# A change to a kernel

A Trainium2 kernel in Tile for eight cores. Each change is traced through the code before it is run; then its result is given, and at the end why.

## The inputs

From the reference program:

~~~python
kernel_name = 'mk_flamingo_gated_d1_seqx_r4_421739'
~~~

The reference program's inputs, by name, type and shape, before any split over the cores:

~~~text
x: bfloat16 [2, 1024, 256]
ctx_1024: bfloat16 [2, 77, 256]
fside_BxS2_0: bfloat16 [2, 77]
g_xattn: bfloat16 [1]
g_ffn: bfloat16 [1]
L0_xattn_Wq: bfloat16 [256, 1024]
L0_xattn_Wk: bfloat16 [256, 1024]
L0_xattn_Wv: bfloat16 [256, 1024]
L0_xattn_Wo: bfloat16 [1024, 256]
L0_ffn_wr: bfloat16 [256, 8]
L0_ffn_br: bfloat16 [8]
L0_ffn_w1: bfloat16 [8, 256, 1024]
L0_ffn_b1: bfloat16 [8, 1024]
L0_ffn_w2: bfloat16 [8, 1024, 256]
L0_ffn_b2: bfloat16 [8, 256]
~~~

## The kernel

This version passes the check below.

~~~python
from contextlib import ExitStack
import concourse.bass as bass
from concourse import mybir
from concourse.libnrt import CoreAddress, get_dma_mask_from_physical
from concourse.masks import make_identity
from concourse.replica_groups import logical_to_physical_core_id
F32 = mybir.dt.float32
BF = mybir.dt.bfloat16
I32 = mybir.dt.int32
F16 = mybir.dt.float16
U32 = mybir.dt.uint32
ALU = mybir.AluOpType
ACT = mybir.ActivationFunctionType
AX = mybir.AxisListType
EPS = 1e-5
def input_shard_spec():
    return {
        "x": ("core_a", ("core_b", "hbm"), None),
        "ctx_1024": ("core_a", None, None),
        "fside_BxS2_0": ("core_a", None),
        "L0_xattn_Wv": (None, ("core_b", "hbm")),
    }
def kernel(tc, ins, outs):
    nc = tc.nc
    x = ins["x"][0]
    ctx = ins["ctx_1024"][0]
    S = 77
    with tc.sbuf_pool(name="sb", bufs=1) as sb, tc.psum_pool(name="ps", bufs=8) as ps, tc.manual_schedule():
        uid = [0]
        def T(shape, dt, name):
            return sb.tile(shape, dt, name=name)
        zz = T([128, 256], BF, "zz")
        def PB(dt=F32, warm=0):
            uid[0] += 1
            p = ps.tile([128, 512 if dt == F32 else 1024], dt, name=f"ps{uid[0]}", tag="ps")
            o = p[:].bitcast(F32) if dt == BF else p[:]
            for _ in range(warm):
                nc.tensor.matmul(o[:, 0:256], lhsT=zz[:, 0:128], rhs=zz[:], start=True, stop=True)
            return p
        def fill(n):
            PB(F32, n)
        xb = T([128, 2, 256], BF, "xb")
        cb = T([S, 256], BF, "cb")
        Wq = T([128, 2, 1024], BF, "Wq")
        Wk = T([128, 2, 1024], BF, "Wk")
        Wv = T([128, 2, 256], BF, "Wv")
        Wo = T([128, 8, 256], BF, "Wo")
        W1 = T([128, 8, 2, 1024], BF, "W1")
        W2K = [(0, 6), (6, 7), (7, 8)]
        W2 = [T([128, 8, k1 - k0, 256], BF, f"W2{k0}") for k0, k1 in W2K]
        wr = T([128, 2, 8], BF, "wr")
        br = T([128, 8], F32, "br")
        row = T([1, 96], BF, "row")
        b1 = T([8, 1024], BF, "b1")
        b2 = T([8, 256], BF, "b2")
        wkv = ins["L0_xattn_Wk"].rearrange("(k p) f -> p k f", p=128)
        wqv = ins["L0_xattn_Wq"].rearrange("(k p) f -> p k f", p=128)
        nc.sync.dma_start(out=xb[:], in_=x.rearrange("(t p) f -> p t f", p=128))
        nc.scalar.dma_start(out=Wk[:, :, 0:512], in_=wkv[:, :, 0:512])
        nc.sync.dma_start(out=cb[:], in_=ctx)
        nc.scalar.dma_start(out=Wq[:, :, 0:512], in_=wqv[:, :, 0:512])
        nc.sync.dma_start(out=Wk[:, :, 512:1024], in_=wkv[:, :, 512:1024])
        nc.sync.dma_start(out=Wq[:, :, 512:1024], in_=wqv[:, :, 512:1024])
        nc.scalar.preload_act_table(ACT.Exp)
        nc.sync.dma_start(out=row[:, 16:16 + S], in_=ins["fside_BxS2_0"][:, :])
        nc.sync.dma_start(out=Wv[:], in_=ins["L0_xattn_Wv"].rearrange("(k p) f -> p k f", p=128))
        nc.sync.dma_start(out=Wo[:], in_=ins["L0_xattn_Wo"].rearrange("(j p) f -> p j f", p=128))
        small = [
            [(wr[:], ins["L0_ffn_wr"].rearrange("(p k) e -> p k e", k=2))],
            [(row[:, 0:1], ins["g_xattn"][None, :]), (row[:, 1:2], ins["g_ffn"][None, :])],
            [(row[:, 2:10], ins["L0_ffn_br"][None, :])],
            [(b1[:], ins["L0_ffn_b1"][:, :])],
            [(b2[:], ins["L0_ffn_b2"][:, :])],
        ]
        def load_w1(e, hold=None, k0=0, k1=2):
            if hold:
                hold(out=W1[0:1, e, k0, 0:2], in_=zz[0:1, 0:2])
            nc.sync.dma_start(out=W1[:, e, k0:k1], in_=ins["L0_ffn_w1"][e].rearrange("(k p) f -> p k f", p=128)[:, k0:k1])
            for dst, src in small[e] if k1 == 2 and e < len(small) else []:
                nc.sync.dma_start(out=dst, in_=src)
        w2v = ins["L0_ffn_w2"].rearrange("e (k p) h -> p e k h", p=128)
        def load_w2():
            for e in range(8):
                nc.sync.dma_start(out=W2[0][:, e], in_=w2v[:, e, 0:6])
            for k, e0, e1 in ((6, 0, 4), (7, 0, 4), (6, 4, 8), (7, 4, 6), (7, 6, 8)):
                nc.sync.dma_start(out=W2[k - 5][:, e0:e1, 0], in_=w2v[:, e0:e1, k])
        pieces = [(i, h) for i in range(2) for h in range(2)]
        every = [T([64, 7, 256], BF, f"every{i}{h}") for i, h in pieces]
        nc.vector.memset(zz[:], 0.0)
        ident = T([128, 128], BF, "ident")
        make_identity(nc, ident[:])
        mhalf = T([128, 2], F32, "mhalf")
        nc.vector.memset(mhalf[:], -0.5)
        nmx = [T([128, 128], BF, f"nmx{i}") for i in range(2)]
        for t in nmx:
            nc.vector.memset(t[:], 0.0)
        vm = T([S, 4, 65], BF, "vm")
        nc.vector.memset(vm[:, :, 64:65], 1.0)
        vall = T([S, 4, 4, 65], BF, "vall")
        ones = T([128, 128], BF, "ones")
        nc.vector.memset(ones[:], 1.0)
        selb = T([128, 8 * S], BF, "selb")
        nc.vector.memset(selb[:], 0.0)
        sel = selb[:].rearrange("p (h s) -> p h s", s=S)
        nc.gpsimd.memset(every[0][:].bitcast(F32), 0.0)
        nc.gpsimd.memset(every[1][:].bitcast(F32), 0.0)
        nc.gpsimd.memset(every[3][:, 4:7].bitcast(F32), 0.0)
        nc.vector.memset(every[2][:], 0.0)
        nc.vector.memset(every[3][:, 0:4], 0.0)
        mv1 = [T([128, 2], F32, f"mv1{i}") for i in range(2)]
        st1 = [T([128, 6], F32, f"st1{i}") for i in range(2)]
        rs1 = [T([128, 1], F32, f"rs1{i}") for i in range(2)]
        ve1 = [T([128, 1], F32, f"ve1{i}") for i in range(2)]
        for i in range(2):
            nc.vector.bn_stats(out=st1[i][:], in_=xb[:, i])
            nc.vector.bn_aggr(out=mv1[i][:], in_=st1[i][:])
            nc.vector.tensor_scalar(out=ve1[i][:], in0=mv1[i][:, 1:2], scalar1=EPS, scalar2=None, op0=ALU.add)
            nc.gpsimd.tensor_tensor(out=rs1[i][:], in0=ve1[i][:], in1=mhalf[:, 0:1], op=ALU.pow)
            if i == 0:
                stack = ExitStack()
                cc = stack.enter_context(tc.collective(replica_groups=[list(range(8))], shared_outs=[vall[:]] + [t[:] for t in every], sems=5))
        for s in range(2):
            v = sel[64 * s:64 * s + 64]
            nc.gpsimd.affine_select(out=v, in_=v, pattern=[[-1, 8], [0, S]], compare_op=ALU.not_equal, fill=1.0, base=0, channel_multiplier=1)
        triU = T([128, 128], BF, "triU")
        iota = T([128, 8, 64], F16, "iota")
        iota8 = T([128, 8], F32, "iota8")
        base = T([128, 2, 8], BF, "base")
        iotaO = T([128, 64], F16, "iotaO")
        thr = T([128, 3, 8], F32, "thr")
        sid = T([128, 5], F32, "sid")
        identh = T([128, 128], F16, "identh")
        identf = T([128, 128], F32, "identf")
        wrf = T([128, 2, 8], F32, "wrf")
        def later():
            nc.gpsimd.memset(triU[:], 1.0)
            nc.gpsimd.affine_select(out=triU[:], in_=triU[:], pattern=[[1, 128]], compare_op=ALU.is_gt, fill=0.0, base=0, channel_multiplier=-1)
            nc.gpsimd.iota(iota[:], [[256, 8], [1, 64]], base=0, channel_multiplier=0, allow_small_or_imprecise_dtypes=True)
            nc.gpsimd.iota(iota8[:], [[1, 8]], base=0, channel_multiplier=0, allow_small_or_imprecise_dtypes=True)
            nc.gpsimd.iota(base[:], [[0, 2], [2, 8]], base=0, channel_multiplier=0, allow_small_or_imprecise_dtypes=True)
            nc.gpsimd.iota(iotaO[:], [[1, 64]], base=64, channel_multiplier=0, allow_small_or_imprecise_dtypes=True)
            nc.gpsimd.iota(thr[:], [[64, 3], [0, 8]], base=64, channel_multiplier=0, allow_small_or_imprecise_dtypes=True)
            nc.gpsimd.iota(sid[:, 0:4], [[512, 4]], base=0, channel_multiplier=1, allow_small_or_imprecise_dtypes=True)
            nc.gpsimd.iota(sid[:, 4:5], [[0, 1]], base=64, channel_multiplier=1, allow_small_or_imprecise_dtypes=True)
            nc.gpsimd.tensor_scalar(out=sid[64:128, 0:4], in0=sid[64:128, 0:4], scalar1=192.0, scalar2=None, op0=ALU.add)
            nc.gpsimd.tensor_scalar(out=sid[64:128, 4:5], in0=sid[64:128, 4:5], scalar1=-64.0, scalar2=None, op0=ALU.add)
            nc.gpsimd.tensor_copy(out=identh[:], in_=ident[:])
            nc.gpsimd.tensor_copy(out=identf[:], in_=ident[:])
            nc.gpsimd.tensor_copy(out=wrf[:], in_=wr[:])
        xn = [T([128, 256], BF, f"xn{i}") for i in range(2)]
        xnT = [T([128, 2, 128], BF, f"xnT{i}") for i in range(2)]
        cT = T([128, 2, S], BF, "cT")
        qT = {(i, a): T([128, 4, 128], BF, f"qT{i}{a}") for i in range(2) for a in range(2)}
        kT = [T([128, 4, S], BF, f"kT{b}") for b in range(2)]
        indf = T([S, 1], F32, "indf")
        tg = T([128, 2], F32, "tg")
        pc = PB(BF, 14)
        for k in range(2):
            nc.tensor.transpose(pc[:, k * 80:k * 80 + S], cb[:, k * 128:(k + 1) * 128], ident[0:S, 0:S])
        nc.scalar.copy(out=cT[:], in_=pc[:, 0:160].rearrange("p (k s) -> p k s", k=2)[:, :, 0:S])
        def ln1(i):
            nc.vector.tensor_scalar(out=xn[i][:], in0=xb[:, i], scalar1=mv1[i][:, 0:1], scalar2=rs1[i][:], op0=ALU.subtract, op1=ALU.mult)
            px = PB(BF)
            for k in range(2):
                nc.tensor.transpose(px[:, k * 128:k * 128 + 128], xn[i][:, k * 128:(k + 1) * 128], ident[:])
            nc.vector.tensor_copy(out=xnT[i][:], in_=px[:, 0:256].rearrange("p (k t) -> p k t", k=2))
        def kproj(b):
            p = PB()
            for j in range(4):
                for k in range(2):
                    nc.tensor.matmul(p[:, j * S:j * S + S], lhsT=Wk[:, k, (4 * b + j) * 128:(4 * b + j + 1) * 128], rhs=cT[:, k, :], start=(k == 0), stop=(k == 1))
            nc.scalar.copy(out=kT[b][:].rearrange("p j s -> p (j s)"), in_=p[:, 0:4 * S])
        def qproj(i, a):
            p = PB()
            for j in range(4):
                for k in range(2):
                    nc.tensor.matmul(p[:, j * 128:j * 128 + 128], lhsT=Wq[:, k, (4 * a + j) * 128:(4 * a + j + 1) * 128], rhs=xnT[i][:, k, :], start=(k == 0), stop=(k == 1))
            nc.scalar.copy(out=qT[i, a][:].rearrange("p j t -> p (j t)"), in_=p[:])
        def vproj():
            pi = PB()
            nc.tensor.matmul(pi[0:S, 0:1], lhsT=row[:, 16:16 + S], rhs=ones[0:1, 0:1], start=True, stop=True)
            p = PB()
            for k in range(2):
                nc.tensor.matmul(p[0:S, 0:256], lhsT=cT[:, k, :], rhs=Wv[:, k, :], start=(k == 0), stop=(k == 1))
            nc.scalar.copy(out=indf[:], in_=pi[0:S, 0:1])
            nc.scalar.activation(vm[:, :, 0:64], p[0:S, 0:256].rearrange("p (h d) -> p h d", d=64), ACT.Copy, scale=indf[:])
            for arm in tc.SwitchCoreId([mybir.EngineType.Pool], n=128):
                q = arm.logical % 4
                total = 0
                for r in range(4):
                    peer = logical_to_physical_core_id(arm.logical - q + r)
                    to = CoreAddress.from_physical(peer)
                    cc.remote_dma(vall[:, q], vm[:], remote_sem=cc.sems[4], pid=to.pnc, routing_id=to.rid, dma_engine_mask=get_dma_mask_from_physical(arm.pa.phys, peer))
                    total += bin(get_dma_mask_from_physical(peer, arm.pa.phys)).count("1")
                cc.wait_inc(cc.sems[4], total, acquire=[vall[:]])
            later()
        def q_of(i, a, jj, s):
            return qT[i, a][64 * s:64 * s + 64, jj, :]
        def k_of(a, jj, s):
            return kT[a][64 * s:64 * s + 64, jj, :]
        nmT = [T([128, 128], BF, f"nmT{i}") for i in range(2)]
        def rowmax(i, a, w=0):
            p = [PB(), PB(F32, w)]
            for jj in range(4):
                for s in range(2):
                    nc.tensor.matmul(p[s][:, jj * S:jj * S + S], lhsT=q_of(i, a, jj, s), rhs=k_of(a, jj, s), start=True, stop=True)
            for s in range(2):
                nc.vector.tensor_reduce(out=nmx[i][:, 64 * s + 4 * a:64 * s + 4 * a + 4], in_=p[s][:, 0:4 * S].rearrange("p (j s) -> p j s", s=S), axis=AX.X, op=ALU.max, negate=True)
        def nmt(i, w=0):
            pt = PB(BF, w)
            nc.tensor.transpose(pt[:, 0:128], nmx[i][:], ident[:])
            nc.scalar.copy(out=nmT[i][:], in_=pt[:, 0:128])
        pT = {(i, a, s): T([S, 4, 128], BF, f"pT{i}{a}{s}") for i in range(2) for a in range(2) for s in range(2)}
        psc = {}
        def score(i, a, w=0):
            psc[i, a] = p = [PB(), PB(F32, w)]
            for jj in range(4):
                for s in range(2):
                    nc.tensor.matmul(p[s][0:S, jj * 128:jj * 128 + 128], lhsT=k_of(a, jj, s), rhs=q_of(i, a, jj, s), start=(jj == 0), stop=False)
        def expo(i, a):
            p = psc[i, a]
            for jj in range(4):
                for s in range(2):
                    r = slice(64 * s, 64 * s + 64)
                    nc.tensor.matmul(p[s][0:S, jj * 128:jj * 128 + 128], lhsT=sel[r, 4 * a + jj, :], rhs=nmT[i][r, :], start=False, stop=(jj == 3))
            for s in range(2):
                nc.scalar.activation(pT[i, a, s][:].rearrange("p j t -> p (j t)"), p[s][0:S], ACT.Exp, scale=0.125)
        cx = {(i, a): T([128, 4, 2, 64], BF, f"cx{i}{a}") for i in range(2) for a in range(2)}
        rc = {(i, a, s): T([128, 4], F32, f"rc{i}{a}{s}") for i in range(2) for a in range(2) for s in range(2)}
        cxT = {(i, a): [T([128, 4, 128], BF, f"cxT{i}{a}")] for i in range(2) for a in range(2)}
        cxT[1, 1] = [T([128, 2, 128], BF, f"cxT11{m}") for m in range(2)]
        x2 = [T([128, 256], F32, f"x2{i}") for i in range(2)]
        def pv(i, a):
            p = [PB(), PB()]
            for s in range(2):
                for jj in range(4):
                    nc.tensor.matmul(p[s][:, jj * 65:jj * 65 + 65], lhsT=pT[i, a, s][:, jj, :], rhs=vall[:, 2 * a + jj // 2, 2 * (jj % 2) + s, :], start=True, stop=True)
            v = [p[s][:, 0:260].rearrange("p (h d) -> p h d", d=65) for s in range(2)]
            for s in range(2):
                nc.vector.reciprocal(out=rc[i, a, s][:], in_=v[s][:, :, 64])
            for s in range(2):
                nc.vector.tensor_tensor(out=cx[i, a][:, :, s, :], in0=v[s][:, :, 0:64], in1=rc[i, a, s][:, :, None].to_broadcast([128, 4, 64]), op=ALU.mult)
        def cxt(i, a):
            n = len(cxT[i, a])
            for m, t in enumerate(cxT[i, a]):
                pt = PB(BF)
                for j in range(4 // n):
                    nc.tensor.transpose(pt[:, j * 128:(j + 1) * 128], cx[i, a][:, 4 // n * m + j].rearrange("p s d -> p (s d)"), ident[:])
                copy = nc.vector.tensor_copy if m or i + a == 0 else nc.scalar.copy
                copy(out=t[:].rearrange("p j t -> p (j t)"), in_=pt[:, 0:512 // n])
        def pair(shape, dt, name):
            return [T(shape, dt, f"{name}{i}") for i in range(2)]
        mv, st, rs, ve = T([128, 2, 2], F32, "mv"), pair([128, 6], F32, "st"), T([128, 2], F32, "rs"), T([128, 2], F32, "ve")
        nm, nmr = T([128, 2], F32, "nm"), T([128, 2], F32, "nmr")
        ctr, sc, m8 = pair([128, 8], F32, "ctr"), pair([128, 8], F32, "sc"), pair([128, 8], F32, "m8")
        i8, oh, jk, code = pair([128, 8], U32, "i8"), pair([128, 8], BF, "oh"), pair([128, 8], F32, "jk"), pair([128, 1], F32, "code")
        xn2, P = pair([128, 256], BF, "xn2_"), [pair([128, 256], BF, f"P{i}h") for i in range(2)]
        x2T = pair([128, 2, 128], F32, "x2T")
        ncs = T([128, 8], F32, "ncs")
        pw, pu, pc2 = {}, {}, {}
        ohT = T([8, 256], BF, "ohT")
        def wo(i, a):
            if a == 0:
                pw[i] = PB()
            for j in range(4):
                nc.tensor.matmul(pw[i][:, 0:256], lhsT=cxT[i, a][j * len(cxT[i, a]) // 4][:, j % (4 // len(cxT[i, a]))], rhs=Wo[:, 4 * a + j, :], start=(a == 0 and j == 0), stop=(a == 1 and j == 3))
        def wo_out(i):
            nc.vector.scalar_tensor_tensor(out=x2[i][:], in0=pw[i][:, 0:256], scalar=tg[:, 0:1], in1=xb[:, i], op0=ALU.mult, op1=ALU.add)
        def ln2(i, step):
            if step == 0:
                nc.vector.bn_stats(out=st[i][:], in_=x2[i][:])
            else:
                nc.vector.bn_aggr(out=mv[:, i], in_=st[i][:])
        def route_t(i):
            pt = PB()
            for k in range(2):
                nc.tensor.transpose(pt[:, k * 128:(k + 1) * 128], x2[i][:].rearrange("t (p k) -> t k p", k=2)[:, k], identf[:])
            nc.scalar.copy(out=x2T[i][:].rearrange("p k t -> p (k t)"), in_=pt[:, 0:256])
        def route_u(i):
            pu[i] = u = PB()
            for k in range(2):
                nc.tensor.matmul(u[:, 0:8], lhsT=x2T[i][:, k], rhs=wrf[:, k, :], start=(k == 0), stop=(k == 1))
        def xnorm(i):
            nc.gpsimd.tensor_scalar(out=xn2[i][:], in0=x2[i][:], scalar1=rs[:, i:i + 1], scalar2=nmr[:, i:i + 1], op0=ALU.mult, op1=ALU.add)
        def pick(i, step):
            if step == 0:
                nc.vector.scalar_tensor_tensor(out=ctr[i][:], in0=ncs[:], scalar=mv[:, i, 0:1], in1=pu[i][:, 0:8], op0=ALU.mult, op1=ALU.add)
            elif step == 1:
                nc.vector.scalar_tensor_tensor(out=sc[i][:], in0=ctr[i][:], scalar=rs[:, i:i + 1], in1=br[:], op0=ALU.mult, op1=ALU.add)
            elif step == 2:
                nc.vector.max(out=m8[i][:], in_=sc[i][:])
            elif step == 3:
                nc.vector.max_index(out=i8[i][:], in_max=m8[i][:], in_values=sc[i][:])
            else:
                nc.vector.tensor_scalar(out=oh[i][:], in0=iota8[:], scalar1=i8[i][:, 0:1], scalar2=None, op0=ALU.is_equal)
        def route_c(i):
            pc2[i] = c = PB()
            nc.tensor.matmul(c[:, 0:8], lhsT=ones[:], rhs=base[:, 0], start=True, stop=False)
            if i:
                nc.tensor.matmul(c[:, 0:8], lhsT=ones[:], rhs=oh[0][:], start=False, stop=False)
            nc.tensor.matmul(c[:, 0:8], lhsT=triU[:], rhs=oh[i][:], start=False, stop=True)
        def slot(i, step):
            if step == 0:
                nc.vector.scalar_tensor_tensor(out=jk[i][:], in0=pc2[i][:, 0:8], scalar=1.0, in1=oh[i][:], op0=ALU.mult, op1=ALU.mult, accum_out=code[i][:])
            else:
                for h in range(2):
                    nc.vector.tensor_scalar(out=P[i][h][:], in0=iota[:, 4 * h:4 * h + 4].rearrange("p e c -> p (e c)"), scalar1=code[i][:], scalar2=None, op0=ALU.is_equal)
        codeh = T([128, 2], F16, "codeh")
        codeB = T([128, 256], F16, "codeB")
        PT = [T([128, 256], BF, f"PT{g}") for g in range(4)]
        pcb = []
        def code_t(step):
            if step:
                nc.scalar.copy(out=codeB[:], in_=pcb[0][:, 0:256])
                return
            p = PB()
            pcb.append(p)
            for i in range(2):
                nc.tensor.matmul(p[:, i * 128:(i + 1) * 128], lhsT=codeh[:, i:i + 1].to_broadcast([128, 128]), rhs=identh[:], start=(i == 0), stop=(i == 1))
        po = {}
        def oh_t():
            p = PB(BF)
            for i in range(2):
                nc.tensor.transpose(p[0:8, i * 128:(i + 1) * 128], oh[i][:], ident[:])
            nc.scalar.copy(out=ohT[:], in_=p[0:8, 0:256])
        def slot_t(g):
            nc.vector.tensor_scalar(out=PT[g][:], in0=codeB[:], scalar1=sid[:, g:g + 1], scalar2=None, op0=ALU.is_equal)
        def residual(i):
            po[i] = PB()
            nc.tensor.matmul(po[i][:, 0:256], lhsT=ohT[:, i * 128:(i + 1) * 128], rhs=b2[:], start=True, stop=False)
        fill(2)
        ln1(0)
        fill(1)
        kproj(0)
        qproj(0, 0)
        ln1(1)
        load_w1(0)
        kproj(1)
        load_w1(1, None, 0, 1)
        qproj(0, 1)
        rowmax(0, 0)
        load_w1(1, nc.vector.tensor_copy, 1, 2)
        vproj()
        load_w1(2)
        for e in range(3, 8):
            load_w1(e)
        load_w2()
        qproj(1, 0)
        rowmax(0, 1)
        qproj(1, 1)
        rowmax(1, 0)
        score(0, 0)
        nmt(0)
        rowmax(1, 1)
        expo(0, 0)
        score(0, 1)
        nmt(1)
        expo(0, 1)
        pv(0, 0)
        score(1, 0)
        expo(1, 0)
        pv(0, 1)
        score(1, 1)
        expo(1, 1)
        cxt(0, 0)
        pv(1, 0)
        cxt(0, 1)
        wo(0, 0)
        pv(1, 1)
        pcs = PB()
        for k in range(2):
            nc.tensor.matmul(pcs[:, 0:8], lhsT=ones[:], rhs=wr[:, k, :], start=(k == 0), stop=False)
        nc.tensor.matmul(pcs[:, 8:16], lhsT=ones[0:1, :], rhs=row[:, 2:10], start=False, stop=True)
        pt = PB()
        nc.tensor.matmul(pt[:, 0:2], lhsT=ones[0:1, :], rhs=row[:, 0:2], start=True, stop=True)
        nc.scalar.activation(tg[:], pt[:, 0:2], ACT.Tanh)
        cxt(1, 0)
        wo(0, 1)
        wo_out(0)
        cxt(1, 1)
        nc.vector.tensor_scalar(out=ncs[:], in0=pcs[:, 0:8], scalar1=-1.0, scalar2=None, op0=ALU.mult)
        nc.vector.tensor_copy(out=br[:], in_=pcs[:, 8:16])
        wo(1, 0)
        wo(1, 1)
        route_t(0)
        b1T = T([128, 8, 8], F32, "b1T")
        pb = PB(BF)
        for f in range(8):
            nc.tensor.transpose(pb[:, 8 * f:8 * f + 8], b1[:, f * 128:(f + 1) * 128], ident[0:8, 0:8])
        ln2(0, 0)
        wo_out(1)
        ln2(0, 1)
        ln2(1, 0)
        ln2(1, 1)
        nc.vector.tensor_scalar(out=ve[:], in0=mv[:, :, 1], scalar1=EPS, scalar2=None, op0=ALU.add)
        nc.gpsimd.tensor_scalar(out=nm[:], in0=mv[:, :, 0], scalar1=-1.0, scalar2=None, op0=ALU.mult)
        nc.gpsimd.tensor_tensor(out=rs[:], in0=ve[:], in1=mhalf[:], op=ALU.pow)
        nc.gpsimd.tensor_tensor(out=nmr[:], in0=nm[:], in1=rs[:], op=ALU.mult)
        xnorm(0)
        xnorm(1)
        route_t(1)
        nc.scalar.copy(out=b1T[:].rearrange("p f e -> p (f e)"), in_=pb[:, 0:64])
        nc.scalar.preload_act_table(ACT.Gelu)
        route_u(0)
        route_u(1)
        pick(0, 0)
        pick(1, 0)
        pick(0, 1)
        pick(1, 1)
        fill(8)
        pick(0, 2)
        pick(1, 2)
        pick(0, 3)
        pick(1, 3)
        pick(0, 4)
        pick(1, 4)
        route_c(0)
        route_c(1)
        pn = PB()
        for i in range(2):
            nc.tensor.matmul(pn[:, 0:8], lhsT=ones[:], rhs=oh[i][:], start=(i == 0), stop=(i == 1))
        oh_t()
        fill(2)
        slot(0, 0)
        slot(1, 0)
        for i in range(2):
            nc.scalar.copy(out=codeh[:, i:i + 1], in_=code[i][:])
        slot(0, 1)
        slot(1, 1)
        pg = [[PB() for h in range(2)] for k in range(2)]
        def gather(i):
            for h in range(2):
                for k in range(2):
                    nc.tensor.matmul(pg[k][h][:, 0:256], lhsT=xn2[i][:, k * 128:(k + 1) * 128], rhs=P[i][h][:], start=(i == 0), stop=(i == 1))
        gather(0)
        v24 = T([128, 3, 8], F32, "v24")
        cm = T([128, 8], F32, "cm")
        ce = T([128, 8], U32, "ce")
        more = T([128, 1], I32, "more")
        nc.vector.tensor_tensor(out=v24[:], in0=pn[:, None, 0:8].to_broadcast([128, 3, 8]), in1=thr[:], op=ALU.subtract)
        nc.vector.max(out=cm[:], in_=v24[:].rearrange("p j e -> p (j e)"))
        nc.vector.max_index(out=ce[:], in_max=cm[:], in_values=v24[:].rearrange("p j e -> p (j e)"))
        nc.vector.tensor_scalar(out=more[:], in0=cm[:, 1:2], scalar1=0.0, scalar2=None, op0=ALU.is_gt)
        xsT = [[T([128, 256], BF, f"xsT{k}{h}") for h in range(2)] for k in range(2)]
        gather(1)
        code_t(0)
        for i in range(2):
            residual(i)
        for h in range(2):
            nc.scalar.copy(out=xsT[0][h][:], in_=pg[0][h][:, 0:256])
            nc.vector.tensor_copy(out=xsT[1][h][:], in_=pg[1][h][:, 0:256])
        class Block:
            def __init__(self, n, bank=None):
                self.n, self.bank = n, bank
                self.ef, self.oe = T([128, 1], F32, f"ef{n}"), T([128, 8], F32, f"oe{n}")
                self.c, self.P = pair([128, 1], F32, f"c{n}_"), pair([128, 64], BF, f"P{n}_")
                self.s = T([128, 1], F32, f"s{n}")
                self.b = [T([128, 8, 8 >> m], F32, f"b{n}{m}") for m in range(4)]
                self.xs = T([128, 2, 64], BF, f"xs{n}")
                self.PT = T([128, 256], BF, f"PT{n}_")
                self.h, self.hp = T([128, 8, 64], BF, f"h{n}"), T([128, 8, 64], F32, f"hp{n}")
                self.W1 = T([128, 2, 1024], BF, f"W1{n}")
                self.W2 = [T([128, k1 - k0, 256], BF, f"W2{n}{k0}") for k0, k1 in W2K]
                self.y = T([128, 256], BF, f"y{n}")
            def find(self, eng):
                eng.tensor_copy(out=self.ef[:], in_=ce[:, self.n:self.n + 1])
                self.e = ce
                sh = self.ef
                if self.n:
                    j, e, sh = (T([128, 1], F32, f"{v}{self.n}") for v in ("j", "e", "sh"))
                    g = T([128, 1], F32, f"g{self.n}")
                    self.e = T([128, 8], U32, f"eu{self.n}")
                    eng.tensor_scalar(out=g[:], in0=self.ef[:], scalar1=8.0, scalar2=None, op0=ALU.is_ge)
                    eng.tensor_scalar(out=j[:], in0=self.ef[:], scalar1=16.0, scalar2=g[:], op0=ALU.is_ge, op1=ALU.add)
                    eng.tensor_scalar(out=g[:], in0=j[:], scalar1=-8.0, scalar2=self.ef[:], op0=ALU.mult, op1=ALU.add)
                    eng.tensor_copy(out=self.ef[:], in_=g[:])
                    eng.tensor_copy(out=self.e[:, self.n:self.n + 1], in_=g[:])
                    eng.tensor_scalar(out=sh[:], in0=j[:], scalar1=0.25, scalar2=g[:], op0=ALU.mult, op1=ALU.add)
                for i in range(2):
                    eng.tensor_scalar(out=self.c[i][:], in0=sh[:], scalar1=-256.0, scalar2=code[i][:], op0=ALU.mult, op1=ALU.add)
                    eng.tensor_scalar(out=self.P[i][:], in0=iotaO[:], scalar1=self.c[i][:], scalar2=None, op0=ALU.is_equal)
                eng.tensor_scalar(out=self.s[:], in0=sh[:], scalar1=256.0, scalar2=sid[:, 4:5], op0=ALU.mult, op1=ALU.add)
                eng.tensor_scalar(out=self.oe[:], in0=iota8[:], scalar1=self.ef[:], scalar2=None, op0=ALU.is_equal)
                eng.tensor_tensor(out=self.b[0][:], in0=b1T[:], in1=self.oe[:, None, :].to_broadcast([128, 8, 8]), op=ALU.mult)
                for n in range(3):
                    m = 4 >> n
                    eng.tensor_tensor(out=self.b[n + 1][:], in0=self.b[n][:, :, 0:m], in1=self.b[n][:, :, m:2 * m], op=ALU.add)
            def psum(self):
                return self.bank or PB()
            def gather(self):
                p = self.psum()
                for k in range(2):
                    for i in range(2):
                        nc.tensor.matmul(p[:, 64 * k:64 * k + 64], lhsT=xn2[i][:, k * 128:(k + 1) * 128], rhs=self.P[i][:], start=(k == 0 and i == 0), stop=(k == 1 and i == 1))
                nc.scalar.copy(out=self.xs[:].rearrange("p k c -> p (k c)"), in_=p[:, 0:128])
            def copy_w1(self):
                self.ev = nc.vector.value_load(self.e[0:1, self.n:self.n + 1], min_val=0, max_val=7)
                nc.vector.tensor_copy(out=self.W1[:], in_=W1[:, bass.ds(self.ev, 1)].rearrange("p o k f -> p (o k) f"))
            def copy_w2(self, n):
                nc.vector.tensor_copy(out=self.W2[n][:], in_=W2[n][:, bass.ds(self.ev, 1)].rearrange("p o k h -> p (o k) h"))
            def w1(self):
                p = self.psum()
                for f in range(8):
                    for k in range(2):
                        nc.tensor.matmul(p[:, 64 * f:64 * f + 64], lhsT=self.W1[:, k, f * 128:(f + 1) * 128], rhs=self.xs[:, k], start=(f == 0 and k == 0), stop=(f == 7 and k == 1))
                nc.vector.tensor_tensor(out=self.hp[:], in0=p[:].rearrange("p (e c) -> p e c", e=8), in1=self.b[3][:].to_broadcast([128, 8, 64]), op=ALU.add)
                nc.scalar.activation(self.h[:], self.hp[:], ACT.Gelu)
            def w2(self, n, direct=False):
                if n == 0:
                    self.py = self.psum()
                k0, k1 = W2K[n]
                for k in range(k0, k1):
                    s = (k + 1) % 2
                    rhs = W2[n][:, bass.ds(self.pe, 1), 0, :].rearrange("p o h -> p (o h)") if direct else self.W2[n][:, k - k0]
                    nc.tensor.matmul(self.py[64 * s:64 * s + 64, 0:256], lhsT=self.h[:, k], rhs=rhs, start=(k < 2), stop=(k > 5))
                if k1 == 8:
                    nc.scalar.copy(out=self.y[:], in_=self.py[:, 0:256])
            def slot_t(self):
                nc.vector.tensor_scalar(out=self.PT[:], in0=codeB[:], scalar1=self.s[:], scalar2=None, op0=ALU.is_equal)
            def back(self, last=False, tiles=(0, 1)):
                back(self.PT, self.y, last, tiles)
        blk = Block(0)
        blk.find(nc.gpsimd)
        blk.copy_w1()
        hT = [T([128, 512], BF, f"hT{f}") for f in range(8)]
        hp = [T([128, 512], F32, f"hp{f}") for f in range(4)] * 2
        for f in range(8):
            p = PB()
            for e in range(8):
                for k in range(2):
                    nc.tensor.matmul(p[:, 64 * e:64 * e + 64], lhsT=W1[:, e, k, f * 128:(f + 1) * 128], rhs=xsT[k][e // 4][:, 64 * (e % 4):64 * (e % 4) + 64], start=(e == 0 and k == 0), stop=(e == 7 and k == 1))
            if f == 4:
                blk.gather()
            nc.vector.tensor_tensor(out=hp[f][:].rearrange("p (e c) -> p e c", e=8), in0=p[:].rearrange("p (e c) -> p e c", e=8), in1=b1T[:, f, :, None].to_broadcast([128, 8, 64]), op=ALU.add)
            nc.scalar.activation(hT[f][:], hp[f][:], ACT.Gelu)
            if f == 0:
                code_t(1)
        blk.w1()
        blk.pe = nc.tensor.value_load(blk.e[0:1, 0:1], min_val=0, max_val=7)
        blk.copy_w2(0)
        for n in range(4):
            slot_t(n)
        blk.slot_t()
        yb = [T([128, 256], BF, f"yb{g}") for g in range(4)]
        py = [PB() for g in range(4)]
        def w2(k, g):
            for s in range(2):
                nc.tensor.matmul(py[g][64 * s:64 * s + 64, 0:256], lhsT=hT[k][:, g * 128 + 64 * s:g * 128 + 64 * s + 64], rhs=W2[max(0, k - 5)][:, 2 * g + s, k if k < 6 else 0], start=(k == 0), stop=(k == 7))
        fo = [T([128, 256], BF, f"fo{i}") for i in range(2)]
        def back(pt, y, last=False, tiles=(0, 1)):
            for i in tiles:
                for s in range(2):
                    nc.tensor.matmul(po[i][64 * s:64 * s + 64, 0:256], lhsT=pt[:, 128 * i + 64 * s:128 * i + 64 * s + 64], rhs=y[:], start=False, stop=last)
        def slots(g, tiles=(0, 1)):
            back(PT[g], yb[g], False, tiles)
        for g in range(4):
            for k in range(6):
                w2(k, g)
        blk.w2(0)
        with tc.If(nc.values_load(more[0:1, 0:1], engines=[mybir.EngineType.PE, mybir.EngineType.DVE, mybir.EngineType.Activation]) > 0, preferred_fallthrough_block=False):
            bank = PB()
            for n in (1, 2):
                rare = Block(n, bank)
                rare.find(nc.vector)
                rare.gather()
                rare.copy_w1()
                rare.w1()
                for half in range(3):
                    rare.copy_w2(half)
                    rare.w2(half)
                rare.slot_t()
                rare.back()
        def yout(g):
            if g == 3:
                nc.vector.tensor_copy(out=yb[g][:], in_=py[g][:, 0:256])
            else:
                nc.scalar.copy(out=yb[g][:], in_=py[g][:, 0:256])
        blk.copy_w2(1)
        for g in range(2):
            for k in range(6, 8):
                w2(k, g)
            yout(g)
        w2(6, 2)
        w2(6, 3)
        blk.w2(1)
        w2(7, 2)
        yout(2)
        slots(0)
        w2(7, 3)
        yout(3)
        slots(1, [0])
        blk.w2(2, True)
        slots(1, [1])
        slots(2)
        for i in range(2):
            slots(3, [i])
            blk.back(True, [i])
            nc.vector.scalar_tensor_tensor(out=fo[i][:], in0=po[i][:, 0:256], scalar=tg[:, 1:2], in1=x2[i][:], op0=ALU.mult, op1=ALU.add)
        rows = outs[0][:, :, :].flatten_outer_dims()
        ov = rows.rearrange("(r t p) f -> p r t f", p=128, t=2)
        oh4 = rows.rearrange("(r t h p) f -> h p r t f", p=64, t=2, h=2)
        for arm in tc.SwitchCoreId([mybir.EngineType.Pool], n=128):
            rank = arm.logical % 8
            first = logical_to_physical_core_id(arm.logical - rank)
            if rank:
                to = CoreAddress.from_physical(first)
                mask = get_dma_mask_from_physical(arm.pa.phys, first)
                for n, (i, h) in enumerate(pieces):
                    cc.remote_dma(every[n][:, rank - 1], fo[i][64 * h:64 * h + 64, :], remote_sem=cc.sems[n], pid=to.pnc, routing_id=to.rid, dma_engine_mask=mask)
            else:
                total = sum(bin(get_dma_mask_from_physical(logical_to_physical_core_id(arm.logical + r), arm.pa.phys)).count("1") for r in range(1, 8))
                for n in range(4):
                    cc.wait_inc(cc.sems[n], total, acquire=[every[n][:]])
        stack.close()
        for i in range(2):
            nc.scalar.dma_start(out=ov[:, 0, i], in_=fo[i][:])
        for n, (i, h) in enumerate(pieces):
            nc.sync.dma_start(out=oh4[h, :, 1:8, i], in_=every[n][:])
~~~

## The check

Each version is built for the chip and then run in the instruction-level simulator with its race detector on. The run must end, and the outputs must be finite and agree with the reference within bounds. A version can fail by a data race, a semaphore race, a deadlock, NaN or inf, wrong values, a read of memory that it has not written, or a refusal by the build. The simulator fills memory that was never written with NaN and refuses most reads of bytes that still belong to an earlier tile. Tile gives a tile its slot at its first write; tiles of one tag take their slots in the order in which the code first writes them, while other ready work may be reordered; a deadlock over slots is found when the kernel is built.

## Change 1, to the kernel above

~~~diff
--- before.py
+++ after.py
@@ -130,6 +130,9 @@
         thr = T([128, 3, 8], F32, "thr")
         sid = T([128, 5], F32, "sid")
         identh = T([128, 128], F16, "identh")
+        nc.gpsimd.memset(thr[:, 0, :], 1000.0)
+        nc.gpsimd.memset(thr[:, 1, :], 64.0)
+        nc.gpsimd.memset(thr[:, 2, :], 1000.0)
         identf = T([128, 128], F32, "identf")
         wrf = T([128, 2, 8], F32, "wrf")
         def later():
@@ -427,6 +430,15 @@
             nc.scalar.copy(out=codeh[:, i:i + 1], in_=code[i][:])
         slot(0, 1)
         slot(1, 1)
+        sm = pair([128, 1], F32, "sm")
+        sm2 = pair([128, 1], F32, "sm2")
+        for i in range(2):
+            nc.vector.tensor_reduce(out=sm[i][:], in_=P[i][0][:], axis=AX.X, op=ALU.add)
+            nc.vector.tensor_reduce(out=sm2[i][:], in_=P[i][1][:], axis=AX.X, op=ALU.add)
+            nc.vector.tensor_tensor(out=sm[i][:], in0=sm[i][:], in1=sm2[i][:], op=ALU.add)
+            nc.vector.tensor_scalar(out=sm[i][:], in0=sm[i][:], scalar1=-64.0, scalar2=64.0, op0=ALU.mult, op1=ALU.add)
+            nc.vector.tensor_tensor(out=code[i][:], in0=code[i][:], in1=sm[i][:], op=ALU.add)
+            nc.scalar.copy(out=codeh[:, i:i + 1], in_=code[i][:])
         pg = [[PB() for h in range(2)] for k in range(2)]
         def gather(i):
             for h in range(2):
@@ -440,7 +452,7 @@
         nc.vector.tensor_tensor(out=v24[:], in0=pn[:, None, 0:8].to_broadcast([128, 3, 8]), in1=thr[:], op=ALU.subtract)
         nc.vector.max(out=cm[:], in_=v24[:].rearrange("p j e -> p (j e)"))
         nc.vector.max_index(out=ce[:], in_max=cm[:], in_values=v24[:].rearrange("p j e -> p (j e)"))
-        nc.vector.tensor_scalar(out=more[:], in0=cm[:, 1:2], scalar1=0.0, scalar2=None, op0=ALU.is_gt)
+        nc.vector.tensor_scalar(out=more[:], in0=cm[:, 0:1], scalar1=0.0, scalar2=None, op0=ALU.is_gt)
         xsT = [[T([128, 256], BF, f"xsT{k}{h}") for h in range(2)] for k in range(2)]
         gather(1)
         code_t(0)
@@ -466,7 +478,7 @@
                 eng.tensor_copy(out=self.ef[:], in_=ce[:, self.n:self.n + 1])
                 self.e = ce
                 sh = self.ef
-                if self.n:
+                if True:
                     j, e, sh = (T([128, 1], F32, f"{v}{self.n}") for v in ("j", "e", "sh"))
                     g = T([128, 1], F32, f"g{self.n}")
                     self.e = T([128, 8], U32, f"eu{self.n}")
@@ -519,7 +531,7 @@
                 nc.vector.tensor_scalar(out=self.PT[:], in0=codeB[:], scalar1=self.s[:], scalar2=None, op0=ALU.is_equal)
             def back(self, last=False, tiles=(0, 1)):
                 back(self.PT, self.y, last, tiles)
-        blk = Block(0)
+        blk = Block(1)
         blk.find(nc.gpsimd)
         blk.copy_w1()
         hT = [T([128, 512], BF, f"hT{f}") for f in range(8)]
@@ -559,7 +571,7 @@
         blk.w2(0)
         with tc.If(nc.values_load(more[0:1, 0:1], engines=[mybir.EngineType.PE, mybir.EngineType.DVE, mybir.EngineType.Activation]) > 0, preferred_fallthrough_block=False):
             bank = PB()
-            for n in (1, 2):
+            for n in (0, 2):
                 rare = Block(n, bank)
                 rare.find(nc.vector)
                 rare.gather()
~~~

### Trace

1. The hunks in order.
 - Three `nc.gpsimd.memset` on `thr` rows 0, 1, 2 (1000, 64, 1000), before `def later()`.
 - New tiles `sm0`, `sm1`, `sm20`, `sm21`; six added instructions per `i` that read `P[i][h]`, alter `code[i]` and rewrite column `i` of `codeh`.
 - `more` now reads `cm[:, 0:1]` instead of `cm[:, 1:2]`.
 - In `find`, `if self.n:` becomes `if True:`, so `Block(0)` also gets `j0`, `e0`, `sh0`, `g0`, `eu0`.
 - `blk = Block(0)` becomes `Block(1)`.
 - The rare loop runs over `(0, 2)` instead of `(1, 2)`.
 No semaphore, PSUM bank or pool tag is altered.

2. The memsets. Do they decide the thresholds? `later()` is called at the end of `vproj()`, and it holds `nc.gpsimd.iota(thr[:], [[64, 3], [0, 8]], base=64, ...)`. The memsets are traced earlier, and the iota covers all 24 columns. Both run on GpSimd, each core writing its own 16 partitions, and Tile tracks the write-after-write. The subtraction into `v24` therefore sees 64, 128, 192 as before. The memsets are dead, and the shape `[128, 8]` in F32 SBUF is legal.

3. The new `code` arithmetic. `P[i][h]` is written by `slot(i, 1)`, both halves, before the reduces. The iota is `256*e + c` with c in 0..63, so the two sums add to 1 for a token at position below 64 and to 0 for an overflow token. `sm*-64+64` gives 0 or 64, and `code` gains 64 only for overflow tokens. The reduce output is F32, so no low-precision accumulation arises. Each operand is SBUF on VectorE, and all start at partition 0.

4. Ordering of `code` and `codeh`. The ScalarE copy of the old `code[i]` precedes the VectorE rewrite, and a second ScalarE copy follows it. These are a WAR, a RAW and a WAW on tiles that Tile tracks. `code_t(0)` comes after the second copy and reads the new `codeh`. No race is found here.

5. Does the shift agree with the blocks? In `find`, `c = code - 256*sh` with `sh = e + 0.25*j`, compared with `iotaO` = 64..127. For j=0 that takes positions 64..127, and for j=1 positions 128..191. An overflow token at position 70 is now coded 134, so only a block with j=1 for its expert reaches it. With `thr` still 64, 128, 192, an expert with 70 tokens gives +6 at j=0 and -58 at j=1. An expert with 50 tokens gives -14 at j=0 and ranks above that -58. The needed block can miss the top three. This gives wrong values if the drawn data has an expert above 64 tokens on a core; the printed lines do not show the counts. The fault is conditional.

6. `more`. `cm[0] > 0` means some expert exceeds 64, so the branch is entered whenever any overflow exists. `cm` is written in full by `nc.vector.max`. The I32 output is unchanged. Legal.

7. `if True` and `Block(1)` under GpSimd. `blk.find(nc.gpsimd)` now runs the `j`/`g` lines on GpSimd: `tensor_scalar` with `is_ge`, `add` and `mult` and pointer scalars, all in SBUF, no PSUM operand. `g` is written before `j` reads it as `scalar2`; `ef` is written by the first copy. `b1T`, `sid`, `iota8` and `iotaO` are SBUF with earlier writers. Each core's own partitions are read throughout, so the Q7 cross-core hazard does not arise inside `find`.

8. Space and names. The set of blocks is still {0, 1, 2}, so the large tiles do not change. New are four `sm` tiles and five small tiles for block 0, each at most 32 bytes per partition: about 288 bytes. `eu0`, `j0`, `sh0` and `g0` clash with no printed name.

9. Which columns of `self.e` exist? In the passing version `blk.n` is 0 and `self.e = ce`, which `max_index` writes in all 8 columns. Now `self.e = T([128, 8], U32, "eu1")`, and its only writer is `eng.tensor_copy(out=self.e[:, self.n:self.n + 1], in_=g[:])`, that is column 1.
 Readers: `copy_w1` loads `self.e[0:1, self.n:self.n + 1]`, column 1, written. That one holds.

10. The other reader is outside the class: `blk.pe = nc.tensor.value_load(blk.e[0:1, 0:1], min_val=0, max_val=7)`. The column is the literal 0. With `blk.e` now `eu1`, it reads column 0 of partition 0. Could another line write it? `eu1` is created only in `find` of the one `Block(1)`; the rare loop builds blocks 0 and 2, which write `eu0` column 0 and `eu2` column 2. With `bufs=1` and a distinct name, `eu1` does not inherit a written tile as its own contents. Nothing writes `eu1[0, 0]` before this load or after it.

11. What follows from the load. It stands outside `tc.If`, straight after `blk.w1()`, so every core executes it on any data. Four bytes that were never written hold the simulator's NaN fill, and a NaN bit pattern taken as U32 lies far above 7. The value is then used in `blk.w2(2, True)` as `W2[n][:, bass.ds(self.pe, 1), 0, :]`, an index into 8 experts. The read is already of unwritten memory, and the indexed operand would also be out of bounds.

12. Remaining places. Rare `Block(0, bank)` with `nc.vector`: `eu0` column 0 is written and `copy_w1` reads column 0, so it agrees; its `w2` uses `self.W2` and never `pe`. Block 2 is as before. `blk.copy_w2` uses `ev`, from column 1, good.

13. Weighing. The value mismatch of step 5 depends on the data and shows only at output comparison. The literal column 0 of `eu1` is read on every core and every schedule, midway through the kernel. The race and space questions closed. The forecast is a failure at the TensorE `value_load`, as a read of memory never written, with an index out of range as its sequel. The change leaves the normal output path in place and reads as a real rework of the overflow blocks.

Verdict before the run: it reads memory that it has not written, or goes out of bounds (chance of passing: 3 in 100).

### Result

The version read memory that it had not written, or went out of bounds.

~~~text
concourse.bass_interp.WorkerFailure: Worker process crashed during simulation: 1 (exit code 1), 2 (exit code 1), 3 (exit code 1), 4 (exit code 1), 5 (exit code 1), 6 (exit code 1), 7 (exit code 1), 8 (exit code 1)
Worker 1 raised RuntimeError: Attempt to read data for sbuf tensor eu1_1459 (id: 166) accessed memory that's uninitialized
(The other workers' errors are in this exception's `raised`, and on stderr.)
~~~

## Trying a fix

Step 10 found it: eu1 in the message is blk.e, with column 1 written and literal column 0 loaded. Index by blk.n. Step 5's mismatch is mended too: later()'s iota overwrites the new thr rows, and row 2 must be 128 for shifted positions 128 to 191.

~~~diff
--- before.py
+++ after.py
@@ -133,5 +133,5 @@
         nc.gpsimd.memset(thr[:, 0, :], 1000.0)
         nc.gpsimd.memset(thr[:, 1, :], 64.0)
-        nc.gpsimd.memset(thr[:, 2, :], 1000.0)
+        nc.gpsimd.memset(thr[:, 2, :], 128.0)
         identf = T([128, 128], F32, "identf")
         wrf = T([128, 2, 8], F32, "wrf")
@@ -143,5 +143,4 @@
             nc.gpsimd.iota(base[:], [[0, 2], [2, 8]], base=0, channel_multiplier=0, allow_small_or_imprecise_dtypes=True)
             nc.gpsimd.iota(iotaO[:], [[1, 64]], base=64, channel_multiplier=0, allow_small_or_imprecise_dtypes=True)
-            nc.gpsimd.iota(thr[:], [[64, 3], [0, 8]], base=64, channel_multiplier=0, allow_small_or_imprecise_dtypes=True)
             nc.gpsimd.iota(sid[:, 0:4], [[512, 4]], base=0, channel_multiplier=1, allow_small_or_imprecise_dtypes=True)
             nc.gpsimd.iota(sid[:, 4:5], [[0, 1]], base=64, channel_multiplier=1, allow_small_or_imprecise_dtypes=True)
@@ -549,5 +548,5 @@
                 code_t(1)
         blk.w1()
-        blk.pe = nc.tensor.value_load(blk.e[0:1, 0:1], min_val=0, max_val=7)
+        blk.pe = nc.tensor.value_load(blk.e[0:1, blk.n:blk.n + 1], min_val=0, max_val=7)
         blk.copy_w2(0)
         for n in range(4):
~~~

The TensorE load now reads the written column, the same expert as copy_w1. Thresholds 1000, 64, 128 select j=1 for original positions 64 to 127 and j=2 for 128 to 191, matching the shifted codes. No tile is added. Remaining risks are an expert above 192 tokens, or a fault inside the branch, which is now entered on any overflow. These look unlikely. Chance of passing: 86 in 100.

The patched version passed the check.

The run confirms that loading column `blk.n` cures the refused read: TensorE now takes the expert that `copy_w1` takes. The `thr` edits were not tested alone, so they are unproven; they give up one value of the change. "for shifted positions 128 to 191" is false: j=2 covers original positions 128 to 191, whose shifted positions are 192 to 255. The patched version was not run on a chip.

## Why change 1 failed

The rule that decides the case is the check's and the message's: a `value_load` may not read bytes that were never written. In the kernel before the change the literal column 0 was safe, because block 0 set `self.e = ce` and `max_index` writes all eight columns of `ce`.

A chip could be harmed as the code shows: `pe` would come from leftover bytes and select `W2[n][:, bass.ds(self.pe, 1), 0, :]` in `blk.w2(2, True)`, so a wrong expert or an address outside the tile (not run).

The trace in hindsight. Steps 9 and 10 decided it, and the result confirms that load. Step 5's doubt was left conditional on unprinted counts, and the failing run stopped before any output. The patched version changed the thresholds together with the load, so its pass does not show whether the old thresholds would have given wrong values on the check's inputs. By the code, its blocks reach original positions up to 191. An expert with more than 192 tokens on a core is not covered: its later shifted codes fall into the next expert's range.

To carry over. When a change gives an object another index or a fresh tile in place of a fully written one, check every read of that tile, inside the class and outside it, against the bytes that its new writers cover. A literal column that only the old index or old tile made valid is easy to miss.
